# A change to a kernel

A Trainium2 kernel in Tile. Each change is traced through the code before it is run; then its result is given, and at the end why.

## The inputs

From the reference program:

~~~python
kernel_name = 'mk_prb_d2_jaxref_r8_5d6802'
~~~

The reference program's inputs, by name, type and shape:

~~~text
L0_attn_x: float32 [2, 512, 256]
L0_attn_rope_cache: float32 [512, 128]
L0_attn_position_ids: int32 [1, 512]
L0_attn_W_qkvz: float32 [256, 12288]
L0_attn_W_ba: float32 [256, 64]
L0_attn_conv_w: float32 [8192, 4]
L0_attn_dt_bias: float32 [32]
L0_attn_A_log: float32 [32]
L0_attn_norm_w: float32 [128]
L0_attn_W_out: float32 [4096, 256]
L0_ffn_w_gate_up: float32 [2048, 256]
L0_ffn_w_proj: float32 [256, 1024]
L1_attn_w_q: float32 [256, 256]
L1_attn_w_k: float32 [256, 64]
L1_attn_w_v: float32 [256, 64]
L1_attn_w_o: float32 [256, 256]
L1_attn_attn_norm_w: float32 [256]
L1_attn_moe_norm_w: float32 [256]
L1_attn_gate_w: float32 [256, 8]
L1_attn_w1: float32 [8, 256, 128]
L1_attn_w3: float32 [8, 256, 128]
L1_attn_w2: float32 [8, 128, 256]
L1_ffn_w1: float32 [1024, 256]
L1_ffn_b1: float32 [1024]
L1_ffn_w2: float32 [256, 1024]
L1_ffn_b2: float32 [256]
~~~

## The kernel

This version passes the check below. Parts that the changes do not touch are left out, as marked.

~~~python
import math
from contextlib import ExitStack, contextmanager, nullcontext
import numpy as np
import concourse.bass as bass
import concourse.tile as tile
from concourse import mybir
from concourse._compat import with_exitstack
F32 = mybir.dt.float32
F32R = mybir.dt.float32r
BF16 = mybir.dt.bfloat16
AF = mybir.ActivationFunctionType
ALU = mybir.AluOpType
AX = mybir.AxisListType
PSUM = bass.MemoryType.PSUM
DRAM = bass.MemoryType.DRAM
P = 128
D = 256
KD = D // P
B = 2
T = 512
N = B * T
HK = 16
HV = 32
NC = T // P
FF0 = 1024
FF1 = 1024
NH = 16
HD = 16
NE = 8
# ... lines 30 to 32 left out
class Pool:
    def __init__(self, g, pool):
        self.g, self.pool = g, pool
    def tile(self, shape, dtype, tag, name, bufs=None):
        t = self.pool.tile(shape, dtype, tag=tag, name=name, bufs=bufs) if bufs else self.pool.tile(shape, dtype, tag=tag, name=name)
        ring = self.g.rings.setdefault((id(self.pool), tag), [bufs or self.pool.bufs, []])
        ring[1].append(t.name)
        return t
def unit(nc):
    return nc.unit() if isinstance(nc, Plan) else nullcontext()
class Op:
    def __init__(self, engine):
        self.engine, self.calls, self.cost, self.lag = engine, [], 0.0, 0.0
        self.before = {}
class Recorder:
    def __init__(self, plan, engine, real):
        self.plan, self.engine, self.real = plan, engine, real
    def __getattr__(self, name):
        return lambda *args, **kwargs: self.plan.record(self.engine, name, getattr(self.real, name), args, kwargs)
class Plan:
    def __init__(self, g):
        self.g, self.ops, self.open, self.inside, self.last = g, [], None, 0, None
        self.seen, self.users = {}, {}
        for name, engine in (("tensor", "PE"), ("vector", "DVE"), ("scalar", "ACT"), ("gpsimd", "POOL"), ("sync", "SP")):
            setattr(self, name, Recorder(self, engine, getattr(g.real, name)))
    @contextmanager
    def unit(self):
        self.inside += 1
        yield
        self.inside -= 1
        if not self.inside:
            self.open = None
    def table(self, out, in_, func, **kw):
        op = self.scalar.activation(out, in_, func, **kw)
        if self.last:
            op.before.setdefault(self.last[0], False)
        if not self.last or self.last[1] != func:
            op.cost += 1290.0
        self.last = op, func
    def record(self, engine, name, call, args, kwargs):
        if self.inside and self.open and self.open.engine == engine:
            op = self.open
        else:
            op = Op(engine)
            self.ops.append(op)
        self.open = op if self.inside else None
        aps = [x for x in (*args, *kwargs.values()) if isinstance(x, bass.AP)]
        out = kwargs["out"] if "out" in kwargs else args[0]
        outs = [out] + [kwargs[k] for k in ("accum_out",) if k in kwargs]
        ins = [x for x in aps if not any(x is o for o in outs)]
        op.calls.append((call, args, kwargs))
        cost, lag = self.price(engine, name, out, ins, args, kwargs)
        op.cost += cost
        op.lag = max(op.lag, lag)
        for x in ins:
            self.touch(op, x, False)
        for x in outs:
            self.touch(op, x, True)
        return op
    def touch(self, op, x, writes):
        p, f = (0, 1), (0, 1)
        if x.space != DRAM:
            step, parts = x.ap[0]
            p0, f0 = divmod(x.offset, step)
            p = p0, p0 + parts
            if x.space != PSUM:
                f = f0, f0 + sum((n - 1) * s for s, n in x.ap[1:]) + 1
        past, kept = self.seen.get(x.name, ()), []
        for old in past:
            o, w, p1, f1 = old
            if p1[0] < p[1] and p[0] < p1[1] and f1[0] < f[1] and f[0] < f1[1] and o is not op:
                turns = writes or w or (x.space == PSUM and o.engine != op.engine)
                if turns and not (x.space == DRAM and writes and w):
                    op.before[o] = True
                if writes and x.space != DRAM and p[0] <= p1[0] and p1[1] <= p[1] and f[0] <= f1[0] and f1[1] <= f[1]:
                    continue
            kept.append(old)
        kept.append((op, writes, p, f))
        self.seen[x.name] = kept
        self.users.setdefault(x.name, {})[op] = None
    @staticmethod
    def price(engine, name, out, ins, args, kwargs):
        n = 1
        for s in out.shape[1:]:
            n *= s
        if name == "dma_start":
            return 480.0, 1000.0 + n * out.shape[0] * 4 / 115.0
        if engine == "PE":
            if name == "transpose":
                return 109.0, 250.0
            w, x = ins[0], ins[1]
            if w.dtype == F32R:
                return max(112.0, n / 2.2) + 14, 250.0
            side = max(w.shape[-1], x.shape[0])
            if side <= 32:
                return 32.0, 250.0
            if side <= 64:
                return 134.0, 250.0
            return 2 * max(n / 1.2 + 4, 107.0) * min(1.0, 1.16 * w.shape[-1] / P), 250.0
        psum = any(x.space == PSUM for x in (out, *ins))
        if engine == "DVE":
            if name == "transpose":
                return 464.0, 150.0
            if name == "scalar_tensor_tensor":
                return 125 + 1.04 * n, 150.0
            if name != "tensor_tensor" and not psum:
                return 65 + 0.66 * n, 150.0
            return 65 + 1.04 * n, 150.0
        if engine == "ACT":
            if "accum_out" in kwargs:
                return 366.0, 170.0
            scaled = any(isinstance(kwargs.get(k), bass.AP) for k in ("scale", "bias"))
            return 110 + 0.84 * n + 36 * scaled, 170.0
        if ALU.pow in args:
            return 160.0 * n + 340, 100.0
        if name == "affine_select":
            return 605.0, 125.0
        return 125 + 2.13 * n, 125.0
    def schedule(self):
        ops = self.ops
        place = {op: n for n, op in enumerate(ops)}
        for bufs, names in self.g.rings.values():
# ... lines 155 to 159 left out
        after = {op: [] for op in ops}
# ... lines 161 to 163 left out
        def gap(o, op):
            if not op.before[o] or o.engine == op.engine == "PE":
                return 0.0
            return min(o.lag, 115.0) if o.engine == op.engine else o.lag
# ... lines 168 to 191 left out
        return order
    def issue(self):
        with self.g.tc.manual_schedule():
            for op in self.schedule():
                for call, args, kwargs in op.calls:
                    call(*args, **kwargs)
def mm_group(nc, out, pairs):
    last = len(pairs) - 1
    with unit(nc):
        for n, (lhsT, rhs) in enumerate(pairs):
            nc.tensor.matmul(out, lhsT, rhs, start=n == 0, stop=n == last)
def split(nc, hi, lo, src, hi_engine=None, lo_engine=None):
    if hi_engine is None or hi_engine is nc.scalar:
        nc.scalar.copy(hi, src)
    else:
        hi_engine.tensor_copy(hi, src)
    (lo_engine or nc.gpsimd).tensor_tensor(lo, src, hi.bitcast(F32), ALU.subtract)
def mm_split(nc, out, pairs, start=True, stop=True):
    steps = []
    for (ah, al), (bh, bl) in pairs:
        if bl is not None:
            steps.append((ah, bl))
        steps.append((ah, bh))
        if al is not None:
            steps.append((al, bh))
    last = len(steps) - 1
    with unit(nc):
        for n, (lhsT, rhs) in enumerate(steps):
            nc.tensor.matmul(out, lhsT, rhs, start=start and n == 0, stop=stop and n == last)
def rsqrt(g, y, x):
    g.nc.gpsimd.tensor_tensor(y, x, g.half.to_broadcast(list(x.shape)), ALU.pow)
def token_layernorm(g, dst, src):
    nc = g.nc
    nt = src.shape[1]
    st = g.tmp.tile([P, nt, 6], F32, tag="bnst", name="bnst")
    mv = g.tmp.tile([P, nt, 2], F32, tag="bnmv", name="bnmv")
# ... lines 228 to 230 left out
    r = g.tmp.tile([P, nt], F32, tag="bnr", name="bnr")
# ... lines 232 to 235 left out
    return mv[:, :, 1], r
def channels(g, src, outs, tag="tr", seqs=range(B)):
    nc = g.nc
    for b in seqs:
        for k in range(KD):
            ps = g.psum(tag)
            for c in range(NC):
                nc.tensor.transpose(ps[:, c * P : (c + 1) * P], src[:, b * NC + c, k * P : (k + 1) * P], g.ident)
            outs(k, slice(b * T, (b + 1) * T), ps)
def ternary_groups(g, pool, wT, src, width, kt):
    nc = g.nc
    for k in range(kt):
        for c0 in range(0, width, T):
            w = min(T, width - c0)
            c = slice(c0, c0 + w)
            def t(name):
                return pool.tile([P, T], BF16, tag=name, name=name)[:, :w]
            raw = pool.tile([P, T], F32, tag="q_raw", name="q_raw", bufs=3)[:, :w]
# ... lines 254 to 267 left out
def ffn0(g, tp, table, acc, xh, xl, w_gu, w_proj):
    nc, tc = g.nc, g.tc
    nf, w = FF0 // P, 2 * P
    block = tp.tile([P, P], F32, tag="block", name="block", bufs=1)
    nc.sync.dma_start(out=block, in_=g.block)
    g.block64 = tp.tile([P, P], BF16, tag="blk", name="blk", bufs=1)
    nc.vector.tensor_copy(g.block64, block)
    guT = tp.tile([P, KD, 2 * FF0], F32R, tag="guT", name="guT", bufs=1)
    prT = tp.tile([P, nf, D], F32R, tag="prT", name="prT", bufs=1)
    ternary_groups(g, tp, guT, lambda k, c: w_gu[k * P : (k + 1) * P, c], 2 * FF0, KD)
    ternary_groups(g, tp, prT, lambda k, c: w_proj[k * P : (k + 1) * P, c], D, nf)
    def products():
        for n in range(N // w):
            t = slice(n * w, (n + 1) * w)
            hh = tp.tile([P, nf, w], F32R, tag="f0h", name="f0h")
            hl = tp.tile([P, nf, w], F32R, tag="f0l", name="f0l")
            tot = g.psum("lv")[0:1, :w]
            for f in range(nf):
# ... lines 286 to 289 left out
                h = tp.tile([P, w], F32, tag="f0s", name="f0s")
# ... lines 291 to 293 left out
                sq = tp.tile([P, w], F32, tag="f0q", name="f0q")
                nc.scalar.activation(sq, h, AF.Square)
                nc.tensor.matmul(tot, g.ones[:, 0:1], sq, start=f == 0, stop=f == nf - 1)
            r = tp.tile([1, w], F32, tag="f0r", name="f0r")
# ... lines 298 to 301 left out
            rc = tp.tile([P, 2], F32, tag="f0c", name="f0c")
# ... lines 303 to 312 left out
def gates(g, pool, table, xh, xl, w_ba, dt_bias, a_log):
    nc, tc = g.nc, g.tc
    nt = B * NC
    def keep(name):
        return pool.tile([P, nt, HV], F32, tag=name, name=name)
    beta, ngc, neg, kd, el = keep("beta"), keep("ngc"), keep("neg"), keep("kd"), keep("el")
    rows = g.dram.tile([B, 2, HV, T], F32, tag="rows", name="rows")
    with tc.tile_pool(name="gt", bufs=1) as tp:
        def t(name):
            return tp.tile([P, nt, HV], F32, tag=name, name=name)
        wba = tp.tile([P, KD, 2 * HV], F32, tag="wba", name="wba")
        nc.sync.dma_start(out=wba, in_=w_ba.rearrange("(k p) n -> p k n", p=P))
        wh = tp.tile([P, KD, 2 * HV], F32R, tag="wbah", name="wbah")
        wl = tp.tile([P, KD, 2 * HV], F32R, tag="wbal", name="wbal")
        split(nc, wh, wl, wba, lo_engine=nc.vector)
        dtb = tp.tile([P, HV], F32, tag="dtb", name="dtb")
        nc.sync.dma_start(out=dtb, in_=dt_bias.partition_broadcast(P))
        na = tp.tile([P, HV], F32, tag="na", name="na")
# ... lines 331 to 339 left out
        upper = tp.tile([P, P], F32, tag="upper", name="upper")
        after = tp.tile([P, P], F32, tag="after", name="after")
        nc.sync.dma_start(out=upper, in_=g.upper)
        nc.sync.dma_start(out=after, in_=g.after)
        def heads(x):
            return x.rearrange("p t (g r) -> p t g r", r=2)
# ... lines 346 to 352 left out
        table(e, e, AF.Ln, bias=g.one)
# ... lines 354 to 366 left out
        for b in range(B):
            for w, src in ((0, gc), (1, eg)):
                hc = tp.tile([P, HV, NC], F32, tag="hc", name="hc", bufs=2)
# ... lines 370 to 372 left out
                hr = tp.tile([P, P], F32, tag="hr", name="hr", bufs=2)
# ... lines 374 to 376 left out
def layer0(g, acc, a):
    nc, tc = g.nc, g.tc
    w_qkvz, w_out = a["w_qkvz"], a["w_out"]
    U = 2 * NC
    with ExitStack() as st:
        def pool(name, bufs, stack=st):
            return Pool(g, stack.enter_context(tc.tile_pool(name=name, bufs=bufs)))
        hp, wp, cp, yp, up = pool("split", 1), pool("gw", 1), pool("gc", 1), pool("gy", 2), pool("gu", 1)
        last = []
        def table(out, in_, func, **kw):
            if isinstance(nc, Plan):
                nc.table(out, in_, func, **kw)
                return
            with ExitStack() as after:
                while last:
                    after.enter_context(tc.issue_after(last.pop()))
                last.append(nc.scalar.activation(out, in_, func, **kw).ins)
        ff = st.enter_context(ExitStack())
        fp = pool("ff", 2, ff)
        xh = hp.tile([P, KD, N], F32R, tag="xh", name="xh")
        xl = hp.tile([P, KD, N], F32R, tag="xl", name="xl")
        xn = fp.tile([P, B * NC, D], F32, tag="f0h", name="xn0")
# ... lines 399 to 402 left out
        beta, ngc, neg, kd, el, rows = gates(g, cp, table, xh, xl, a["w_ba"], a["dt_bias"], a["a_log"])
        conv = cp.tile([P, 64, 4], F32, tag="conv", name="conv")
        nc.sync.dma_start(out=conv, in_=a["conv_w"])
        normw = cp.tile([P, 1], F32, tag="normw", name="normw")
        nc.sync.dma_start(out=normw, in_=a["norm_w"].unsqueeze(1))
        ws = {}
        def load(name, c0, width, bufs):
            pool = wp if name == "wk" else wl
            hi = pool.tile([P, KD, width], F32R, tag=f"{name}h", name=f"{name}h", bufs=bufs)
            lo = pool.tile([P, KD, width], F32R, tag=f"{name}l", name=f"{name}l", bufs=bufs)
            for c in range(0, width, 2 * P):
                raw = wp.tile([P, KD, 2 * P], F32, tag="raw", name="raw", bufs=2)
                nc.sync.dma_start(out=raw, in_=w_qkvz[:, c0 + c : c0 + c + 2 * P].rearrange("(k p) n -> p k n", p=P))
                split(nc, hi[:, :, c : c + 2 * P], lo[:, :, c : c + 2 * P], raw)
            ws[name] = hi, lo
        def convolved(name, group, b, dst):
            s = slice(b * T + group % 4 * P, b * T + (group % 4 + 1) * P)
            hi, lo = ws[name]
            ps = g.psum("mm")
            mm_split(nc, ps, [((xh[:, k, s], xl[:, k, s]), (hi[:, k, :], lo[:, k, :])) for k in range(KD)])
            tap = conv[:, group, :]
            nc.scalar.activation(dst, ps, AF.Identity, scale=tap[:, 3:4])
            for j in (1, 2, 3):
                nc.vector.scalar_tensor_tensor(dst[:, j:], ps[:, : T - j], tap[:, 3 - j : 4 - j], dst[:, j:], op0=ALU.mult, op1=ALU.add)
# ... lines 427 to 430 left out
        def chunk_rows(src):
            ps = g.psum("tr").rearrange("p (c d) -> p c d", c=NC)
            with unit(nc):
                for c in range(NC):
                    nc.tensor.transpose(ps[:, c, :], src[:, c * P : (c + 1) * P], g.ident)
            return ps
        def squares(dst, ps):
            with unit(nc):
                for c in range(NC):
                    nc.scalar.activation(ps[:, c, :], ps[:, c, :], AF.Square, accum_out=dst[:, c : c + 1])
        def started(h):
            seqs = heads[h] = [Seq() for b in range(B)]
            for b, s in enumerate(seqs):
                s.b, s.h, s.units = b, h, []
            return seqs
        def keys_pre(h, seqs):
            for s in seqs:
                s.k = yp.tile([P, T], F32, tag="k", name="k", bufs=7)
                convolved("wk", HK + h, s.b, s.k)
        def weights(h):
            if h + 2 < HK and (h + 2) % 4 == 0:
                load("wk", (HK // 4 + (h + 2) // 4) * 6 * P, T, 1)
            if h % 4 == 0:
                load("wq", h // 4 * 6 * P, T, 1)
            if h % 2 == 0:
                load("wv", (HK // 2 + h // 2) * 6 * P, T, 1)
            load("wz", h * 6 * P + T, 2 * P, 1)
        def decays(h, seqs):
            for s in seqs:
                b = s.b
                s.units = []
                for r in range(2):
                    u = Unit()
                    u.s, u.r, u.vh = s, r, 2 * h + r
                    u.e = up.tile([P, NC, P], F32, tag="e", name="e", bufs=12)
# ... lines 466 to 470 left out
        def keys_norm(h, seqs):
            for s in seqs:
                ps = chunk_rows(s.k)
                s.rows = yp.tile([P, NC, P], F32, tag="krows", name="krows", bufs=6)
                nc.scalar.copy(s.rows, ps)
                s.ss = up.tile([P, NC], F32, tag="kss", name="kss", bufs=6)
                squares(s.ss, ps)
        def keys_decay(h, seqs):
            for s in seqs:
                b = s.b
                cols = slice(b * NC, (b + 1) * NC)
                rk = up.tile([P, NC], F32, tag="rk", name="rk", bufs=2)
                r2 = up.tile([P, NC], F32, tag="r2", name="r2", bufs=2)
                s.rinv = up.tile([P, NC], F32, tag="rinv", name="rinv", bufs=6)
# ... lines 485 to 488 left out
                s.c = up.tile([P, NC, 2], F32, tag="cc", name="cc", bufs=6)
                s.nc = up.tile([P, NC, 2], F32, tag="ncc", name="ncc", bufs=6)
                s.ckd = up.tile([P, NC, 2], F32, tag="ckd", name="ckd", bufs=6)
# ... lines 492 to 500 left out
                s.nt = up.tile([P, U, P], F32, tag="nt", name="nt", bufs=4)
# ... lines 502 to 506 left out
        def base_load(seqs):
            scr = g.dram.tile([B, U, 4, 32, 32], F32, tag="scr1", name="scr1", bufs=2)
            for s in seqs:
                for m in range(4):
                    d = slice(32 * m, 32 * m + 32)
                    nc.sync.dma_start(out=scr[s.b, :, m].rearrange("u j i -> j u i"), in_=s.nt[d, :, d])
            nb = up.tile([P, 32, 32], F32, tag="nb", name="nb", bufs=1)
            for two in range(2):
                nc.sync.dma_start(out=nb[64 * two : 64 * two + 64].rearrange("p j i -> p (j i)"), in_=scr.rearrange("b u m j i -> (b u m) (j i)"))
            return nb
        def base(nb):
            xc = up.tile([P, 16, 32], F32, tag="xc", name="xc", bufs=1)
            nc.sync.dma_start(out=xc.rearrange("p q i -> p (q i)"), in_=g.eyes)
            tmp = up.tile([P, 136], F32, tag="xtmp", name="xtmp", bufs=1)
# ... lines 521 to 526 left out
            scr = g.dram.tile([B, U, 4, 16, 2, 32], F32, tag="scr2", name="scr2", bufs=2)
# ... lines 528 to 530 left out
        def inverse(h, seqs, scr):
# ... lines 532 to 542 left out
            for s in seqs:
                xt, x, nt = s.xt, s.x, s.nt
                s.a = ul.tile([P, U, 32], F32, tag="a", name="a32", bufs=2)
# ... lines 546 to 562 left out
            for s in seqs:
                s.a = ul.tile([P, U, 64], F32, tag="a", name="a64", bufs=2)
# ... lines 565 to 574 left out
        def queries(h, s):
            ps = g.psum("mm").rearrange("p (c i) -> p c i", c=NC)
            with unit(nc):
                for c in range(NC):
                    d = slice(c * P, (c + 1) * P)
                    nc.tensor.matmul(ps[:, c, :], s.k[:, d], s.q[:, d], start=True, stop=True)
            for u in s.units:
                nc.vector.tensor_tensor(u.e, u.e, ps, ALU.mult)
        def values(u):
            ps = chunk_rows(u.v)
            u.vb = ul.tile([P, NC, P], F32, tag="vb", name="vb", bufs=6)
            nc.vector.tensor_tensor(u.vb, ps, u.s.rinv.unsqueeze(2).to_broadcast([P, NC, P]), ALU.mult)
        def started_queries(s):
            s.qg = ul.tile([P, 2, T - P], F32, tag="qg", name="qg", bufs=2)
            nc.sync.dma_start(out=s.qg, in_=rows[s.b, 1, 2 * s.h : 2 * s.h + 2, P:].unsqueeze(0).to_broadcast([P, 2, T - P]))
            nc.gpsimd.tensor_tensor(s.qg, s.qg, s.q[:, P:].unsqueeze(1).to_broadcast([P, 2, T - P]), ALU.mult)
        def scan(s, c):
            t8 = s.b * NC + c
            d = slice(c * P, (c + 1) * P)
            def t2(name, bufs):
                return ul.tile([P, 2, P], F32, tag=name, name=name, bufs=bufs)
            def ps4():
                return g.psum("sc").rearrange("p (w r i) -> p w r i", w=2, r=2)
# ... lines 598 to 629 left out
        def finish(h, seqs):
            ps = g.psum("lv")
            for s in seqs:
                nc.scalar.activation(s.q, s.q, AF.Square, scale=math.sqrt(1e-6) * P)
                for u in s.units:
                    u.sq = ul.tile([P, T], F32, tag="vb", name="zsq", bufs=6)
# ... lines 636 to 644 left out
            rows = ul.tile([P, T], F32, tag="a", name="zrow", bufs=2)
# ... lines 646 to 651 left out
            tot = ul.tile([P, B, 2, NC], F32, tag="tot", name="tot", bufs=2)
# ... lines 653 to 655 left out
        def project(h, seqs, tot):
            f = ul.tile([P, B, 2, NC], F32, tag="ftok", name="ftok", bufs=2)
            flat = [x.rearrange("p b r c -> p (b r c)") for x in (f, tot)]
            rsqrt(g, *flat)
            return f
# ... lines 661 to 674 left out
        def out_weights(h):
            w = yl.tile([P, 2, D], F32, tag="wo", name="wo", bufs=2)
            nc.sync.dma_start(out=w, in_=w_out[h])
            nc.vector.tensor_scalar(w, w, normw, None, op0=ALU.mult)
            wo[h] = w
        def keys(h, seqs):
            if not seqs[0].units:
                decays(h, seqs)
            keys_norm(h, seqs)
            keys_decay(h, seqs)
            return base_load(seqs)
# ... lines 686 to 700 left out
        for n in range(nxt):
            x = zp.tile([P, U, P], F32, tag=f"xt{n}", name=f"xt{n}")
            nc.gpsimd.memset(x, 0.0)
            xts.append(x)
        for n in range(2):
            x = zp.tile([P, U, 64], F32, tag=f"xb{n}", name=f"xb{n}")
# ... lines 707 to 711 left out
        for h in range(HK):
# ... lines 713 to 716 left out
            for s in cur:
                s.q = vp.tile([P, T], F32, tag="q", name="q", bufs=4)
                convolved("wq", h, s.b, s.q)
                for u in s.units:
                    u.v = vp.tile([P, T], F32, tag="v", name="v", bufs=4)
# ... lines 722 to 730 left out
            for s in cur:
                t = slice(s.b * T, (s.b + 1) * T)
                s.z = yl.tile([P, 2, T], F32, tag="z", name="z", bufs=4)
# ... lines 734 to 765 left out
def top2(g, pool, table, index, hm, gw):
    nc = g.nc
    nt = B * NC
    ps = g.psum("mm")[:, : nt * NE].rearrange("p (t e) -> p t e", e=NE)
# ... lines 770 to 772 left out
    def te(name):
        return pool.tile([P, nt, NE], F32, tag=name, name=name)
    def t1(name):
        return pool.tile([P, nt], F32, tag=name, name=name)
    def over(x):
        return x.unsqueeze(2).to_broadcast([P, nt, NE])
# ... lines 779 to 785 left out
    def best(name):
        v, at, one, first = t1(f"{name}v"), te(f"{name}a"), te(f"{name}o"), t1(f"{name}f")
        nc.vector.tensor_reduce(v, p, AX.X, ALU.max)
        nc.vector.tensor_tensor(at, p, over(v), ALU.is_equal)
        nc.vector.scalar_tensor_tensor(at, at, -100.0, index.unsqueeze(1).to_broadcast([P, nt, NE]), op0=ALU.mult, op1=ALU.add)
        nc.vector.tensor_reduce(first, at, AX.X, ALU.min)
        nc.vector.tensor_tensor(one, at, over(first), ALU.is_equal)
        return v, one
# ... lines 794 to 801 left out
    c = pool.tile([P, NE, nt], F32, tag="gc", name="gcw")
    nc.vector.tensor_tensor(c.rearrange("p e t -> p t e"), o1, o2, ALU.add)
    pt = g.psum("mm")[: nt * NE, :P]
    nc.tensor.transpose(pt, c.rearrange("p e t -> p (e t)"), g.ident)
    cs = pool.tile([nt * NE, P], F32, tag="gcs", name="gcs")
    nc.vector.tensor_copy(cs, pt)
    rows = g.dram.tile([NE, N], F32, tag="erows", name="erows")
    nc.sync.dma_start(out=rows.rearrange("e (t p) -> (e t) p", p=P), in_=cs)
    return rows
def layer1(g, out, acc, a):
    nc, tc = g.nc, g.tc
    nt, nf = B * NC, FF1 // P
    with ExitStack() as st:
        def pool(name, bufs=1, stack=st, **kw):
            return stack.enter_context(tc.tile_pool(name=name, bufs=bufs, **kw))
        wp, cp, sp = pool("l1w"), pool("l1"), pool("l1s", 2)
        last = []
        def table(out, in_, func, **kw):
            with tc.issue_after(last.pop()) if last else nullcontext():
                last.append(nc.scalar.activation(out, in_, func, **kw).ins)
        def const(name):
            c = wp.tile([P, CONSTS[name].shape[1]], F32, tag=name, name=name)
            nc.sync.dma_start(out=c, in_=getattr(g, name))
            return c
        def column(name, src, k):
            c = wp.tile([P, k], F32, tag=name, name=name)
            nc.sync.dma_start(out=c, in_=src.rearrange("(k p) -> p k", p=P))
            return c
        def loaded(pool, name, src, shape):
            hi = pool.tile([P, *shape], F32R, tag=f"{name}h", name=f"{name}h")
            lo = pool.tile([P, *shape], F32R, tag=f"{name}l", name=f"{name}l")
            for n in range(shape[0]):
                raw = pool.tile([P, *shape[1:]], F32, tag=f"{name}r", name=f"{name}r", bufs=2)
                nc.sync.dma_start(out=raw, in_=src(n))
                split(nc, hi[:, n], lo[:, n], raw)
            return hi, lo
        def ternary_whole(dst, src, kt, width):
            n = kt * width
            raw = wp.tile([P, kt, width], F32, tag="x2", name="tw")
            nc.sync.dma_start(out=raw, in_=src.rearrange("(k p) n -> p k n", p=P))
            f = raw.rearrange("p a b -> p (a b)")
            ab = wp.tile([P, n], BF16, tag="twa", name="twa")
            s = sp.tile([P, 1], F32, tag="tws", name="tws")
# ... lines 845 to 847 left out
            hi = sp.tile([P, 1], F32, tag="twh", name="twh")
            lo = sp.tile([P, 1], F32, tag="twl", name="twl")
# ... lines 850 to 853 left out
        f1 = wp.tile([P, KD, FF1], F32R, tag="f1", name="f1")
        f2 = wp.tile([P, nf, D], F32R, tag="f2", name="f2")
        ternary_whole(f1, a["f1"], KD, FF1)
        ternary_whole(f2, a["f2"], nf, D)
        wqkv = wp.tile([P, KD, D + 8 * HD], F32, tag="wqkv", name="wqkv")
        nc.sync.dma_start(out=wqkv, in_=a["w_qkv"].rearrange("(k p) n -> p k n", p=P))
        anw = column("anw", a["anorm_w"], KD)
        wqh = wp.tile([P, KD, D + 8 * HD], F32R, tag="wqh", name="wqh")
        wql = wp.tile([P, KD, D + 8 * HD], F32R, tag="wql", name="wql")
# ... lines 863 to 868 left out
        b2s = wp.tile([P, D], F32, tag="b2s", name="b2s")
# ... lines 870 to 873 left out
        cmask = wp.tile([P, P], BF16, tag="cmask", name="cmask")
        nc.vector.tensor_copy(cmask, below)
        identb = wp.tile([P, P], BF16, tag="identb", name="identb")
        nc.vector.tensor_copy(identb, g.ident)
        xn = cp.tile([P, nt, D], F32, tag="xn1", name="xn1")
        xh = cp.tile([P, KD, N], F32R, tag="xh1", name="xh1")
        xl = cp.tile([P, KD, N], F32R, tag="xl1", name="xl1")
        at = st.enter_context(ExitStack())
        ap = pool("l1a", 1, at)
        qs = [ap.tile([P, NH // 2, T], F32R, tag=f"qs{b}", name=f"qs{b}") for b in range(B)]
        ks = [ap.tile([P, 2, 4, T], F32R, tag=f"ks{b}", name=f"ks{b}") for b in range(B)]
        v = ap.tile([P, nt, 4, 32], F32, tag="v", name="v")
        nc.gpsimd.memset(v[:, :, :, HD : HD + 1], 1.0)
        nc.gpsimd.memset(v[:, :, :, HD + 1 :], 0.0)
        for b in range(B):
            nc.gpsimd.memset(ks[b][64:, 0].bitcast(F32), 0.0)
            nc.gpsimd.memset(ks[b][:64, 1].bitcast(F32), 0.0)
        qt = at.enter_context(ExitStack())
        qp = pool("l1q", 1, qt)
        q3s, k3s = [], []
        for n in range(2):
            q3 = qp.tile([P, NH, 64], F32R, tag=f"q3{n}", name=f"q3{n}")
            k3 = qp.tile([P, 4, 2, 64], F32R, tag=f"k3{n}", name=f"k3{n}")
            nc.gpsimd.memset(q3[:, :, 48:].bitcast(F32), 0.0)
            nc.gpsimd.memset(k3[:, :, :, 50:].bitcast(F32), 0.0)
            nc.gpsimd.memset(k3[:, :, :, 48:50].bitcast(F32), -1.0)
            q3s.append(q3)
            k3s.append(k3)
        def normed(b):
            i0 = b * NC
            i = slice(i0, i0 + NC)
            var, r0 = token_layernorm(g, xn[:, i], acc[:, i])
            channels(g, xn, lambda k, t, ps: split(nc, xh[:, k, t], xl[:, k, t], ps, lo_engine=nc.vector), "mm", [b])
            r = sp.tile([P, NC], F32, tag="rms1", name="rms1")
            nc.vector.tensor_tensor(r, r0, r0, ALU.mult)
            nc.vector.tensor_tensor(r, r, var, ALU.mult)
            nc.vector.tensor_scalar(r, r, 1e-5, None, op0=ALU.add)
            rsqrt(g, r, r)
            ar = qp.tile([P, NC, 2, 8], F32, tag="ar", name="ar", bufs=2)
            for w, x in ((0, cos), (1, sin)):
                nc.vector.tensor_tensor(ar[:, :, w, :], x, r.unsqueeze(2).to_broadcast([P, NC, 8]), ALU.mult)
            for c in range(NC):
                nc.vector.tensor_tensor(acc[:, i0 + c, :], acc[:, i0 + c, :], b2s, ALU.add)
            return r, ar
        def qkv(b, c, r, ar):
            i = b * NC + c
            t, tc_ = slice(i * P, (i + 1) * P), slice(c * P, (c + 1) * P)
            q3, k3 = q3s[i % 2], k3s[i % 2]
            ps = g.psum("mm")[:, : D + 8 * HD]
            mm_split(nc, ps, [((xh[:, k, t], xl[:, k, t]), (wqh[:, k, :], wql[:, k, :])) for k in range(KD)])
            nc.scalar.activation(v[:, i, :, :HD], ps[:, D + 4 * HD :].rearrange("p (h d) -> p h d", d=HD), AF.Identity, scale=r[:, c : c + 1])
            x = ps[:, : D + 4 * HD].rearrange("p (h i two) -> p h i two", two=2, i=8)
            nh = NH + 4
            xc = qp.tile([P, nh, 8, 2], F32, tag="xc", name="xc", bufs=2)
            xs = qp.tile([P, nh, 8, 2], F32, tag="xs", name="xs", bufs=2)
            for dst, w in ((xc, 0), (xs, 1)):
                nc.vector.tensor_tensor(dst, x, ar[:, c, w, :].unsqueeze(1).unsqueeze(3).to_broadcast([P, nh, 8, 2]), ALU.mult)
            nc.gpsimd.tensor_tensor(xc[:, :, :, 0], xc[:, :, :, 0], xs[:, :, :, 1], ALU.subtract)
            nc.gpsimd.tensor_tensor(xc[:, :, :, 1], xc[:, :, :, 1], xs[:, :, :, 0], ALU.add)
            rot = xc.rearrange("p h i two -> p h (i two)")
            qr, kr = rot[:, :NH], rot[:, NH:]
            nc.scalar.copy(q3[:, :, :HD], qr)
            nc.scalar.copy(q3[:, :, HD : 2 * HD], qr)
            nc.vector.tensor_tensor(q3[:, :, 2 * HD : 3 * HD], qr, q3[:, :, :HD].bitcast(F32), ALU.subtract)
            kr2 = kr.unsqueeze(2).to_broadcast([P, 4, 2, HD])
            nc.scalar.copy(k3[:, :, :, :HD], kr2)
            nc.scalar.copy(k3[:, :, :, 2 * HD : 3 * HD], kr2)
            nc.vector.tensor_tensor(k3[:, :, :, HD : 2 * HD], kr2, k3[:, :, :, :HD].bitcast(F32), ALU.subtract)
            for n0, src in ((0, q3), (4, q3), (None, k3)):
                pt = g.psum("tr").rearrange("p (n t) -> p n t", n=4)
                s = src.rearrange("p a b -> p (a b)") if src is q3 else src.rearrange("p a b c -> p (a b c)")
                for n in range(4):
                    m = (n0 or 0) + n
                    nc.tensor.transpose(pt[:, n, :], s[:, m * P : (m + 1) * P].bitcast(F32), g.ident)
                if n0 is None:
                    nc.scalar.copy(ks[b][:64, 0, :, tc_], pt[:64])
                    nc.vector.tensor_copy(ks[b][64:, 1, :, tc_], pt[64:])
                elif n0:
                    nc.vector.tensor_copy(qs[b][:, n0 : n0 + 4, tc_], pt)
                else:
                    nc.scalar.copy(qs[b][:, n0 : n0 + 4, tc_], pt)
        def ffn1(n):
            w = 2 * P
            t = slice(n * w, (n + 1) * w)
            hh = cp.tile([P, nf, w], F32R, tag="f1h", name="f1h")
            hl = cp.tile([P, nf, w], F32R, tag="f1l", name="f1l")
            for f in range(0, nf, 2):
                ps = g.psum("mm").rearrange("p (f t) -> p f t", f=2)
                h = sp.tile([P, 2, w], F32, tag="f1g", name="f1g")
                for k2 in range(2):
                    c = slice((f + k2) * P, (f + k2 + 1) * P)
                    mm_split(nc, ps[:, k2, :], [((f1[:, k, c], None), (xh[:, k, t], xl[:, k, t])) for k in range(KD)])
                for k2 in range(2):
                    table(h[:, k2, :], ps[:, k2, :], AF.Gelu, bias=b1s[:, f + k2 : f + k2 + 1])
                split(nc, hh[:, f : f + 2, :], hl[:, f : f + 2, :], h, hi_engine=nc.gpsimd, lo_engine=nc.vector)
            ps = g.psum("mm").rearrange("p (c d) -> p c d", c=2)
            for c in range(2):
                d = slice(c * P, (c + 1) * P)
                mm_split(nc, ps[:, c, :], [((hh[:, f, d], hl[:, f, d]), (f2[:, f, :], None)) for f in range(nf)])
            i = slice(2 * n, 2 * n + 2)
            nc.vector.tensor_tensor(acc[:, i, :], ps, acc[:, i, :], ALU.add)
        def maxima(b, kv):
            m = aq.tile([P, NC, 4], F32, tag="m", name="m")
            mp = aq.tile([P, NC, 4, 2], F32R, tag="mp", name="mp")
            for c in range(NC):
                w = (c + 1) * P
                for h4 in range(4):
                    ps = g.psum("lv")[:, :w]
                    nc.tensor.matmul(ps, qs[b][:, 2 * kv + h4 // 2, c * P : w], ks[b][:, h4 % 2, kv, :w], start=True, stop=True)
                    nc.vector.tensor_tensor_reduce(ps, ps, causal[:, T - w :], 1.0, -3e38, ALU.add, ALU.max, m[:, c, h4 : h4 + 1])
            nc.gpsimd.tensor_copy(mp[:, :, :, 0], m)
            nc.gpsimd.tensor_tensor(mp[:, :, :, 1], m, mp[:, :, :, 0].bitcast(F32), ALU.subtract)
            pt = g.psum("lv")[:8]
            for c in range(NC):
                nc.tensor.transpose(pt[:, c * P : (c + 1) * P], mp[:, c].rearrange("p h w -> p (h w)").bitcast(F32), g.ident)
            mt = aq.tile([8, T], F32R, tag="mt", name="mt")
            nc.scalar.copy(mt, pt)
            for hh in range(2):
                for w in range(2):
                    p = 64 * hh + 48 + w
                    nc.sync.dma_start(out=qs[b][p : p + 1, 2 * kv : 2 * kv + 2, :].bitcast(F32), in_=mt[2 * hh + w :: 4, :].bitcast(F32))
        def attention(b, kv, ao):
            po = g.psum("sc")
            for j in range(NC):
                w = T - j * P
                per = T // w
                e = aq.tile([P, 4, T], F32, tag="e1", name="e1")[:, :, :w]
                for h0 in range(0, 4, per):
                    ps = g.psum("tr")[:, : per * w].rearrange("p (h t) -> p h t", h=per)
                    for h4 in range(h0, h0 + per):
                        nc.tensor.matmul(ps[:, h4 - h0, :], ks[b][:, h4 % 2, kv, j * P : (j + 1) * P], qs[b][:, 2 * kv + h4 // 2, j * P :], start=h4 == h0, stop=False)
                    nc.tensor.matmul(ps[:, :, :P], identb, cmask.unsqueeze(1).to_broadcast([P, per, P]), start=False, stop=True)
                    table(e[:, h0 : h0 + per, :], ps, AF.Exp)
                with ExitStack() as after:
                    for h4 in (3, 2, 1, 0):
                        m = nc.tensor.matmul(po[32 * h4 : 32 * h4 + 32, j * P :], v[:, b * NC + j, kv, :], e[:, h4, :], start=j == 0, stop=j == NC - 1)
                        after.enter_context(tc.issue_after(m.ins))
            os = aq.tile([P, T], F32, tag="os", name="os")
            nc.vector.tensor_copy(os, po)
            pt = g.psum("mm").rearrange("p (c h d) -> p c h d", c=NC, d=32)
            for c in range(NC):
                nc.tensor.transpose(pt[:, c].rearrange("p h d -> p (h d)"), os[:, c * P : (c + 1) * P], g.ident)
            rs = aq.tile([P, NC, 4], F32, tag="rs", name="rs")
            nc.vector.reciprocal(rs, pt[:, :, :, HD])
            for c in range(NC):
                d = ao[:, c, kv * 4 * HD : (kv + 1) * 4 * HD].rearrange("p (h d) -> p h d", d=HD)
                nc.vector.tensor_tensor(d, pt[:, c, :, :HD], rs[:, c, :].unsqueeze(2).to_broadcast([P, 4, HD]), ALU.mult)
        def attended(b, ao):
            aoh = aq.tile([P, KD, T], F32R, tag="aoh", name="aoh", bufs=1)
            aol = aq.tile([P, KD, T], F32R, tag="aol", name="aol", bufs=1)
            for k in range(KD):
                pt = g.psum("mm")
                for c in range(NC):
                    nc.tensor.transpose(pt[:, c * P : (c + 1) * P], ao[:, c, k * P : (k + 1) * P], g.ident)
                split(nc, aoh[:, k, :], aol[:, k, :], pt, lo_engine=nc.vector)
            for c in range(0, NC, 2):
                ps = g.psum("mm").rearrange("p (c d) -> p c d", c=2)
                for n in range(2):
                    d = slice((c + n) * P, (c + n + 1) * P)
                    mm_split(nc, ps[:, n, :], [((aoh[:, k, d], aol[:, k, d]), (woh[:, k, :], wol[:, k, :])) for k in range(KD)])
                i = slice(b * NC + c, b * NC + c + 2)
                nc.vector.tensor_tensor(x2[:, i, :], ps, xn[:, i, :], ALU.add)
# ... lines 1036 to 1039 left out
        qt.close()
        aq = pool("l1b", 2, at)
        x2 = wp.tile([P, nt, D], F32, tag="x2", name="x2")
        ffn1(0)
        ffn1(1)
        groups = [(b, kv) for b in range(B) for kv in range(4)]
        ahead = 2
        aos = [aq.tile([P, NC, D], F32, tag="ao", name="ao") for b in range(B)]
        for n in range(len(groups) + ahead):
            if n < len(groups):
                maxima(*groups[n])
            if n >= ahead:
                b, kv = groups[n - ahead]
                attention(b, kv, aos[b])
                if kv == 3:
                    attended(b, aos[b])
        at.close()
        mp, mq = pool("l1m"), pool("l1n", 2)
        gwh, gwl = loaded(mp, "gw", lambda n: a["gate_w"][n * P : (n + 1) * P, :], [KD, NE])
        w1h, w1l = loaded(mp, "w1", lambda n: a["w1"][n].rearrange("(k p) i -> p k i", p=P), [NE, KD, P])
        w3h, w3l = loaded(mp, "w3", lambda n: a["w3"][n].rearrange("(k p) i -> p k i", p=P), [NE, KD, P])
        w2h, w2l = loaded(mp, "w2", lambda n: a["w2"][n], [NE, D])
        r2 = sp.tile([P, nt], F32, tag="rms", name="rms")
        for i in range(nt):
            j = sp.tile([P, D], F32, tag="junk", name="junk")
# ... lines 1065 to 1068 left out
        mh = mp.tile([P, KD, N], F32R, tag="mh", name="mh")
        ml = mp.tile([P, KD, N], F32R, tag="ml", name="ml")
# ... lines 1071 to 1073 left out
        def weighted(k, t, ps):
            nc.scalar.activation(mh[:, k, t], ps, AF.Identity, scale=mnw[:, k : k + 1])
            nc.vector.scalar_tensor_tensor(ml[:, k, t], ps, mnw[:, k : k + 1], mh[:, k, t].bitcast(F32), op0=ALU.mult, op1=ALU.subtract)
        channels(g, hm, weighted, "mm")
        rows = top2(g, mp, table, index, (mh, ml), (gwh, gwl))
        ffn1(2)
        ffn1(3)
        for b in range(B):
# ... lines 1082 to 1084 left out
            for e in range(NE):
                cw = mq.tile([P, T], F32, tag="cw", name="cw")
# ... lines 1087 to 1090 left out
                x = mq.tile([P, T], F32, tag="f1g", name="ea")
# ... lines 1092 to 1094 left out
                ah = mq.tile([P, T], F32R, tag="eh", name="eh")
                al = mq.tile([P, T], F32R, tag="el", name="el")
# ... lines 1097 to 1100 left out
            for c in range(NC):
                i = b * NC + c
                o = mq.tile([P, D], F32, tag="o", name="o")
                nc.vector.tensor_tensor(o, pos[c // 2][:, c % 2, :], acc[:, i, :], ALU.add)
                nc.sync.dma_start(out=out[i * P : (i + 1) * P, :], in_=o)
@with_exitstack
def tile_two_layers(ctx: ExitStack, tc: tile.TileContext, a, out):
    nc = tc.nc
    g = Ctx()
    g.nc, g.real, g.tc, g.rings = nc, nc, tc, {}
    cp = ctx.enter_context(tc.tile_pool(name="const", bufs=1))
    xp = ctx.enter_context(tc.tile_pool(name="acts", bufs=1))
    g.tmp = ctx.enter_context(tc.tile_pool(name="tmp", bufs=2))
    g.dram = Pool(g, ctx.enter_context(tc.tile_pool(name="dram", bufs=1, space=DRAM)))
    nt = B * NC
    acc = xp.tile([P, nt, D], F32, tag="acc", name="acc")
    nc.sync.dma_start(out=acc, in_=a["x"].rearrange("(t p) d -> p t d", p=P))
    at, first = 0, sum(c.shape[1] for n, c in CONSTS.items() if n in FIRST)
    allc = cp.tile([P, first], F32, tag="allc", name="allc")
    nc.sync.dma_start(out=allc, in_=a["consts"][:, :first])
    for n, c in CONSTS.items():
        w = c.shape[1]
        setattr(g, n, allc[:, at : at + w] if n in FIRST else a["consts"][:, at : at + w])
        at += w
    for n, v in (("eps5", 1e-5), ("eps6", 1e-6), ("eps_f32", float(np.finfo(np.float32).eps)), ("one", 1.0), ("half", -0.5)):
        c = cp.tile([P, 1], F32, tag=n, name=n)
        nc.vector.memset(c, v)
        setattr(g, n, c)
    pp = Pool(g, ctx.enter_context(tc.tile_pool(name="psum", bufs=2, space=PSUM)))
    g.psum = lambda tag: pp.tile([P, T], F32, tag=tag, name=tag, bufs=2)
    layer0(g, acc, a)
    layer1(g, out, acc, a)
# ... lines 1133 to 1150 left out
def _rope():
    half = HD // 2
    inv = (np.float32(1.0) / np.float32(10000.0) ** (np.arange(half, dtype=np.float32) / np.float32(half))).astype(np.float32)
    ang = np.arange(T, dtype=np.float32)[:, None] * inv[None, :]
    t = np.stack([np.cos(ang), np.sin(ang)])
    return t.reshape(2, NC, P, half).transpose(2, 0, 1, 3).reshape(P, -1)
CONSTS = _consts()
FIRST = ("ident", "ones")
# ... lines 1159 to 1186 left out
def kernel(**inputs):
# ... lines 1188 to 1190 left out
    arrays, args = {}, {}
    for name, v in _layout(inputs).items():
        arrays[f"in_{name}"] = v
        args[name] = nc.dram_tensor(f"in_{name}", v.shape, mybir.dt.from_np(v.dtype), kind="ExternalInput").ap()
    out = nc.dram_tensor("out_0", (N, D), F32, kind="ExternalOutput").ap()
# ... lines 1196 to 1201 left out
~~~

## The check

Each version is built for the chip and then run in the instruction-level simulator with its race detector on. The run must end, and the outputs must be finite and agree with the reference within bounds. A version can fail by a data race, a semaphore race, a deadlock, NaN or inf, wrong values, a read of memory that it has not written, or a refusal by the build. The simulator fills memory that was never written with NaN and refuses most reads of bytes that still belong to an earlier tile. Tile gives a tile its slot at its first write; tiles of one tag take their slots in the order in which the code first writes them, while other ready work may be reordered; a deadlock over slots is found when the kernel is built.

## Change 1, to the kernel above

~~~diff
--- before.py
+++ after.py
@@ -37,6 +37,7 @@
         t = self.pool.tile(shape, dtype, tag=tag, name=name, bufs=bufs) if bufs else self.pool.tile(shape, dtype, tag=tag, name=name)
         ring = self.g.rings.setdefault((id(self.pool), tag), [bufs or self.pool.bufs, []])
         ring[1].append(t.name)
+        self.g.rows[t.name] = math.prod(shape[1:])
         return t
 def unit(nc):
     return nc.unit() if isinstance(nc, Plan) else nullcontext()
@@ -79,6 +80,8 @@
         aps = [x for x in (*args, *kwargs.values()) if isinstance(x, bass.AP)]
         out = kwargs["out"] if "out" in kwargs else args[0]
         outs = [out] + [kwargs[k] for k in ("accum_out",) if k in kwargs]
+        if name == "tensor_tensor_reduce":
+            outs.append(args[-1])
         ins = [x for x in aps if not any(x is o for o in outs)]
         op.calls.append((call, args, kwargs))
         cost, lag = self.price(engine, name, out, ins, args, kwargs)
@@ -93,8 +96,9 @@
         p, f = (0, 1), (0, 1)
         if x.space != DRAM:
             step, parts = x.ap[0]
-            p0, f0 = divmod(x.offset, step)
-            p = p0, p0 + parts
+            row = self.g.rows.get(x.name, step)
+            p0, f0 = divmod(x.offset, row)
+            p = p0, p0 + (parts - 1) * (step // row) + 1
             if x.space != PSUM:
                 f = f0, f0 + sum((n - 1) * s for s, n in x.ap[1:]) + 1
         past, kept = self.seen.get(x.name, ()), []
@@ -813,12 +817,22 @@
     nt, nf = B * NC, FF1 // P
     with ExitStack() as st:
         def pool(name, bufs=1, stack=st, **kw):
-            return stack.enter_context(tc.tile_pool(name=name, bufs=bufs, **kw))
+            return Pool(g, stack.enter_context(tc.tile_pool(name=name, bufs=bufs, **kw)))
         wp, cp, sp = pool("l1w"), pool("l1"), pool("l1s", 2)
         last = []
         def table(out, in_, func, **kw):
+            if isinstance(nc, Plan):
+                nc.table(out, in_, func, **kw)
+                return
             with tc.issue_after(last.pop()) if last else nullcontext():
                 last.append(nc.scalar.activation(out, in_, func, **kw).ins)
+        def planned():
+            nonlocal nc
+            nc = g.nc = Plan(g)
+        def issued():
+            nonlocal nc
+            nc.issue()
+            nc = g.nc = g.real
         def const(name):
             c = wp.tile([P, CONSTS[name].shape[1]], F32, tag=name, name=name)
             nc.sync.dma_start(out=c, in_=getattr(g, name))
@@ -888,12 +902,11 @@
         for b in range(B):
             nc.gpsimd.memset(ks[b][64:, 0].bitcast(F32), 0.0)
             nc.gpsimd.memset(ks[b][:64, 1].bitcast(F32), 0.0)
-        qt = at.enter_context(ExitStack())
-        qp = pool("l1q", 1, qt)
+        aq = pool("l1b", 2, at)
         q3s, k3s = [], []
         for n in range(2):
-            q3 = qp.tile([P, NH, 64], F32R, tag=f"q3{n}", name=f"q3{n}")
-            k3 = qp.tile([P, 4, 2, 64], F32R, tag=f"k3{n}", name=f"k3{n}")
+            q3 = aq.tile([P, NH, 64], F32R, tag="ao", name="q3")
+            k3 = aq.tile([P, 4, 2, 64], F32R, tag="os", name="k3")
             nc.gpsimd.memset(q3[:, :, 48:].bitcast(F32), 0.0)
             nc.gpsimd.memset(k3[:, :, :, 50:].bitcast(F32), 0.0)
             nc.gpsimd.memset(k3[:, :, :, 48:50].bitcast(F32), -1.0)
@@ -909,7 +922,7 @@
             nc.vector.tensor_tensor(r, r, var, ALU.mult)
             nc.vector.tensor_scalar(r, r, 1e-5, None, op0=ALU.add)
             rsqrt(g, r, r)
-            ar = qp.tile([P, NC, 2, 8], F32, tag="ar", name="ar", bufs=2)
+            ar = aq.tile([P, NC, 2, 8], F32, tag="ar", name="ar", bufs=2)
             for w, x in ((0, cos), (1, sin)):
                 nc.vector.tensor_tensor(ar[:, :, w, :], x, r.unsqueeze(2).to_broadcast([P, NC, 8]), ALU.mult)
             for c in range(NC):
@@ -924,8 +937,8 @@
             nc.scalar.activation(v[:, i, :, :HD], ps[:, D + 4 * HD :].rearrange("p (h d) -> p h d", d=HD), AF.Identity, scale=r[:, c : c + 1])
             x = ps[:, : D + 4 * HD].rearrange("p (h i two) -> p h i two", two=2, i=8)
             nh = NH + 4
-            xc = qp.tile([P, nh, 8, 2], F32, tag="xc", name="xc", bufs=2)
-            xs = qp.tile([P, nh, 8, 2], F32, tag="xs", name="xs", bufs=2)
+            xc = aq.tile([P, nh, 8, 2], F32, tag="mt", name="xc")
+            xs = aq.tile([P, nh, 8, 2], F32, tag="e1", name="xs")
             for dst, w in ((xc, 0), (xs, 1)):
                 nc.vector.tensor_tensor(dst, x, ar[:, c, w, :].unsqueeze(1).unsqueeze(3).to_broadcast([P, nh, 8, 2]), ALU.mult)
             nc.gpsimd.tensor_tensor(xc[:, :, :, 0], xc[:, :, :, 0], xs[:, :, :, 1], ALU.subtract)
@@ -984,8 +997,9 @@
             nc.gpsimd.tensor_copy(mp[:, :, :, 0], m)
             nc.gpsimd.tensor_tensor(mp[:, :, :, 1], m, mp[:, :, :, 0].bitcast(F32), ALU.subtract)
             pt = g.psum("lv")[:8]
-            for c in range(NC):
-                nc.tensor.transpose(pt[:, c * P : (c + 1) * P], mp[:, c].rearrange("p h w -> p (h w)").bitcast(F32), g.ident)
+            with unit(nc):
+                for c in range(NC):
+                    nc.tensor.transpose(pt[:, c * P : (c + 1) * P], mp[:, c].rearrange("p h w -> p (h w)").bitcast(F32), g.ident)
             mt = aq.tile([8, T], F32R, tag="mt", name="mt")
             nc.scalar.copy(mt, pt)
             for hh in range(2):
@@ -1000,19 +1014,20 @@
                 e = aq.tile([P, 4, T], F32, tag="e1", name="e1")[:, :, :w]
                 for h0 in range(0, 4, per):
                     ps = g.psum("tr")[:, : per * w].rearrange("p (h t) -> p h t", h=per)
-                    for h4 in range(h0, h0 + per):
-                        nc.tensor.matmul(ps[:, h4 - h0, :], ks[b][:, h4 % 2, kv, j * P : (j + 1) * P], qs[b][:, 2 * kv + h4 // 2, j * P :], start=h4 == h0, stop=False)
-                    nc.tensor.matmul(ps[:, :, :P], identb, cmask.unsqueeze(1).to_broadcast([P, per, P]), start=False, stop=True)
+                    with unit(nc):
+                        for h4 in range(h0, h0 + per):
+                            nc.tensor.matmul(ps[:, h4 - h0, :], ks[b][:, h4 % 2, kv, j * P : (j + 1) * P], qs[b][:, 2 * kv + h4 // 2, j * P :], start=h4 == h0, stop=False)
+                        nc.tensor.matmul(ps[:, :, :P], identb, cmask.unsqueeze(1).to_broadcast([P, per, P]), start=False, stop=True)
                     table(e[:, h0 : h0 + per, :], ps, AF.Exp)
-                with ExitStack() as after:
-                    for h4 in (3, 2, 1, 0):
-                        m = nc.tensor.matmul(po[32 * h4 : 32 * h4 + 32, j * P :], v[:, b * NC + j, kv, :], e[:, h4, :], start=j == 0, stop=j == NC - 1)
-                        after.enter_context(tc.issue_after(m.ins))
+                with unit(nc):
+                    for h4 in range(4):
+                        nc.tensor.matmul(po[32 * h4 : 32 * h4 + 32, j * P :], v[:, b * NC + j, kv, :], e[:, h4, :], start=j == 0, stop=j == NC - 1)
             os = aq.tile([P, T], F32, tag="os", name="os")
             nc.vector.tensor_copy(os, po)
             pt = g.psum("mm").rearrange("p (c h d) -> p c h d", c=NC, d=32)
-            for c in range(NC):
-                nc.tensor.transpose(pt[:, c].rearrange("p h d -> p (h d)"), os[:, c * P : (c + 1) * P], g.ident)
+            with unit(nc):
+                for c in range(NC):
+                    nc.tensor.transpose(pt[:, c].rearrange("p h d -> p (h d)"), os[:, c * P : (c + 1) * P], g.ident)
             rs = aq.tile([P, NC, 4], F32, tag="rs", name="rs")
             nc.vector.reciprocal(rs, pt[:, :, :, HD])
             for c in range(NC):
@@ -1037,9 +1052,8 @@
             n = normed(b)
             for c in range(NC):
                 qkv(b, c, *n)
-        qt.close()
-        aq = pool("l1b", 2, at)
         x2 = wp.tile([P, nt, D], F32, tag="x2", name="x2")
+        planned()
         ffn1(0)
         ffn1(1)
         groups = [(b, kv) for b in range(B) for kv in range(4)]
@@ -1053,12 +1067,14 @@
                 attention(b, kv, aos[b])
                 if kv == 3:
                     attended(b, aos[b])
+        issued()
         at.close()
         mp, mq = pool("l1m"), pool("l1n", 2)
         gwh, gwl = loaded(mp, "gw", lambda n: a["gate_w"][n * P : (n + 1) * P, :], [KD, NE])
         w1h, w1l = loaded(mp, "w1", lambda n: a["w1"][n].rearrange("(k p) i -> p k i", p=P), [NE, KD, P])
         w3h, w3l = loaded(mp, "w3", lambda n: a["w3"][n].rearrange("(k p) i -> p k i", p=P), [NE, KD, P])
         w2h, w2l = loaded(mp, "w2", lambda n: a["w2"][n], [NE, D])
+        planned()
         r2 = sp.tile([P, nt], F32, tag="rms", name="rms")
         for i in range(nt):
             j = sp.tile([P, D], F32, tag="junk", name="junk")
@@ -1103,14 +1119,15 @@
                 o = mq.tile([P, D], F32, tag="o", name="o")
                 nc.vector.tensor_tensor(o, pos[c // 2][:, c % 2, :], acc[:, i, :], ALU.add)
                 nc.sync.dma_start(out=out[i * P : (i + 1) * P, :], in_=o)
+        issued()
 @with_exitstack
 def tile_two_layers(ctx: ExitStack, tc: tile.TileContext, a, out):
     nc = tc.nc
     g = Ctx()
-    g.nc, g.real, g.tc, g.rings = nc, nc, tc, {}
+    g.nc, g.real, g.tc, g.rings, g.rows = nc, nc, tc, {}, {}
     cp = ctx.enter_context(tc.tile_pool(name="const", bufs=1))
     xp = ctx.enter_context(tc.tile_pool(name="acts", bufs=1))
-    g.tmp = ctx.enter_context(tc.tile_pool(name="tmp", bufs=2))
+    g.tmp = Pool(g, ctx.enter_context(tc.tile_pool(name="tmp", bufs=2)))
     g.dram = Pool(g, ctx.enter_context(tc.tile_pool(name="dram", bufs=1, space=DRAM)))
     nt = B * NC
     acc = xp.tile([P, nt, D], F32, tag="acc", name="acc")
~~~

### Trace

1. The diff, in order.
- `Pool.tile` records `self.g.rows[t.name] = math.prod(shape[1:])`.
- `record` adds `args[-1]` to the outputs of `tensor_tensor_reduce`.
- `touch` derives partition ranges from `row` instead of `step`.
- `layer1.pool` returns a `Pool`; `table` gets a `Plan` branch; `planned` and `issued` are new.
- Pool `l1q` is gone. `l1b` opens earlier; q3, k3, xc, xs move to tags `ao`, `os`, `mt`, `e1`; `ar` goes to `l1b`.
- `unit` wraps the transposes in `maxima` and the matmuls and transposes in `attention`; the chain of `issue_after` on the `po` matmuls goes.
- Two planned regions: ffn1(0) through attention, then the `rms` code through the output DMA.
- `g.rows` starts as a dict; `g.tmp` becomes a `Pool`.

2. Does every name exist before use? `g.real, g.tc, g.rings, g.rows` are set before the first `Pool`. `nonlocal nc` binds the `nc` of `layer1`, assigned by `nc, tc = g.nc, g.tc`. `normed`, `ffn1`, `maxima`, `attention`, `attended` and `weighted` read that cell at call time; `channels`, `rsqrt` and `top2` read `g.nc`, which is set along with it. Both paths see the same object.

3. Do the tile calls fit `Pool.tile(self, shape, dtype, tag, name, bufs=None)`? Every printed call in `layer1` and `top2` gives `tag=` and `name=`. `loaded` gives `bufs=2`, which is accepted. The names `q3`, `k3` now repeat across n = 0, 1; layer 0 repeats names such as `"k"` with `bufs=7` while `seen` and `users` are keyed by `x.name`, so tile names are distinct there.

4. Tag sharing in `l1b`, bufs 2.
- `ao`: q3 is 16·64·4 = 4096 B, ao is 4·256·4 = 4096 B. First writes are q3, q3, ao0, ao1.
- `os`: k3 is 4·2·64·4 = 2048 B, os is 2048 B.
- `mt`: xc is 20·8·2·4 = 1280 B, mt is 2048 B per partition.
- `e1`: xs is 1280 B, e is 8192 B.

No slot grows. q3 and k3 stay live through eight `qkv` calls, and neither `ao` nor `os` is written during those, so two slots suffice. xc and xs rotate: call 2 takes the slot of call 0, whose last readers are `k3[..]` copies of call 0. Nothing in call 0 depends on call 2. The only added space is `ar`, 2·4·2·8·4 = 512 B, against `l1q` disappearing; growth is small.

5. Stale bytes in the reused slots? ao is read in `attended` after kv = 3; each kv writes columns kv·64..kv·64+63 for four c, so all 256 columns are filled. os is fully written by `tensor_copy(os, po)`. For e, j = 3 gives w = 128, per = 4, one pass h0 = 0; j = 0 gives w = 512, per = 1, four passes. All `[:, :, :w]` is written before the `po` matmuls. mt has 8 rows, all copied from `pt`. No unwritten byte is read.

6. `touch`. Why `row`? `mt[2 * hh + w :: 4, :]` has a first step of 4·512 = 2048 with 2 partitions. For hh = 1, w = 1 the offset is 3·512 = 1536: `divmod(1536, 512)` = (3, 0), p = (3, 3 + 1·4 + 1) = (3, 8), which contains rows 3 and 7. For the ordinary `qs[b][p : p + 1, 2*kv : 2*kv+2]`, row = 8·512 = 4096; p0 = 48, range (48, 49), f from 1024·kv for 1024 elements. Tiles of raw pools (`acc`, `allc`) fall back to `step`, giving the old formula. The F32R to F32 bitcasts keep the element size, so row counts stay right.

7. Ordering in `maxima`. The scores read `qs[b][:, 2*kv + h4//2, ...]`; the four DMAs later write partitions 48, 49, 112, 113 of it. Read first, then write: `turns` is true, `before[o] = True`. The attention matmuls read p (0, 128) of the same columns, overlap the DMA writes, and so follow them. The reduce passes `ps` as both `args[0]` and `args[1]`; by identity it is only an output, but a write is ordered against every overlapping access. `m[:, c, h4:h4+1]` is now an output, so `gpsimd.tensor_copy(mp.., m)` waits for all 16 columns. Without that hunk the copy could have been planned early; with it the edge exists.

8. PSUM accumulation under planning. `ps` in `attention`: one unit holds its score matmuls plus the mask matmul, so they issue contiguously; only h4 == h0 has `start`, which clears the bank's bits, and the rest overwrite disjoint columns or add the mask. Could `po` lose a partial sum? Units j = 0..3 all touch `po` with f = (0, 1), so each later unit has an edge from the earlier one. For j = 0 all 512 columns of each quadrant are started; j = 3 adds on columns 384..511. The Trainium skill states that a `first_mm` clears only the quadrants written, and that PE matmuls complete in program order. Reversing h4 from 3..0 to 0..3 changes nothing, since the four write disjoint quadrants.

9. `ffn1` holds two groups in one bank, k2 = 0 then 1. Each `mm_split` is one unit, so group 0 ends before group 1 starts; the second `start` clears bits and leaves data. The `table` reads follow through the PSUM edge. `channels` and `attended` transposes are not units, but successive writes of one PSUM tile are ordered and nothing accumulates.

10. `price` operands: `ins[0], ins[1]` exist for each matmul; `identb` and `cmask` broadcast are both inputs. `tensor_tensor_reduce` on DVE reaches the psum branch. Recorder calls return an `Op`; the only `.ins` uses printed are in `table`, after the early return, and the attention one is deleted.

11. Can the slot rings make a cycle? In plan 1 each tile of tags m, mp, mt, e1, os, rs, f1h, f1l, f1g and of the PSUM tags has its last user recorded before the tile `bufs` later is first used; `po` (tag sc, two slots) is one per group. Program order is then a valid order. x2 shares `wp` tag `x2` with two earlier `tw` tiles, consumed before the plan. `schedule` is partly left out; it already meets rings holding tiles from outside a plan, as `g.psum` is a shared `Pool`.

12. Across plans: `issued()` precedes `at.close()`, so all l1a and l1b accesses are emitted before those pools close. The second `issued()` stands inside the `with`, before `mp` and `mq` close. The DRAM tile `rows` is written then read by `cw`; `turns` is true and it is not write-write, so an edge exists. The two plans see different `seen` tables, but plan 1 is issued wholly before plan 2 is traced, and Tile makes its own semaphores from the accesses. Expert lines and the `rms` lines are left out and not judged.

13. Removed ordering: only `issue_after` edges on one PE queue, replaced by the unit order. Closing `l1q` is replaced by slot releases of the same tags.

14. Weighing: no printed line gives a fault. The riskiest access is the reduce's output `m`, read by GpSimd in a planned order; `outs.append(args[-1])` closes it. Next is the strided `mt` read, closed by `divmod(x.offset, row)`. Remaining doubt sits in the unseen schedule and expert lines. The forecast is that the version passes.

Verdict before the run: it passes the check (chance of passing: 77 in 100).

### Result

The version passed the check.

## Why change 1 passed

A near version read memory that it had not written, or went out of bounds:

~~~text
RuntimeError: Attempt to read data for sbuf tensor mt_14215 (id: 1582) accessed memory that's potentially conflicting with
  - z_3704 (line 37, id: 1413)
  - z_3796 (line 37, id: 1461)
  - xc_14101 (line 37, id: 1561)
~~~

From that version to this one:

~~~diff
--- before.py
+++ after.py
@@ -38,4 +38,5 @@
         ring = self.g.rings.setdefault((id(self.pool), tag), [bufs or self.pool.bufs, []])
         ring[1].append(t.name)
+        self.g.rows[t.name] = math.prod(shape[1:])
         return t
 def unit(nc):
@@ -96,6 +97,7 @@
         if x.space != DRAM:
             step, parts = x.ap[0]
-            p0, f0 = divmod(x.offset, step)
-            p = p0, p0 + parts
+            row = self.g.rows.get(x.name, step)
+            p0, f0 = divmod(x.offset, row)
+            p = p0, p0 + (parts - 1) * (step // row) + 1
             if x.space != PSUM:
                 f = f0, f0 + sum((n - 1) * s for s, n in x.ap[1:]) + 1
@@ -1123,5 +1125,5 @@
     nc = tc.nc
     g = Ctx()
-    g.nc, g.real, g.tc, g.rings = nc, nc, tc, {}
+    g.nc, g.real, g.tc, g.rings, g.rows = nc, nc, tc, {}, {}
     cp = ctx.enter_context(tc.tile_pool(name="const", bufs=1))
     xp = ctx.enter_context(tc.tile_pool(name="acts", bufs=1))
~~~

The easiest place to break is the read `mt[2 * hh + w :: 4, :]` in the four DMAs of `maxima`. `touch` must link each DMA to `nc.scalar.copy(mt, pt)`, because inside a plan the calls are reordered by these edges.

The copy covers partitions 0 to 8 and elements 0 to 512. Each DMA's first step is 4·512 = 2048. The near version divided by that step: offsets 0, 512, 1024 and 1536 all gave partition range (0, 2), with element ranges starting at 0, 512, 1024 and 1536. Only the first overlaps the copy, so three of the four DMAs got no edge from the copy and could be placed before it. The message shows such a read: `mt_14215` meets bytes of `xc_14101`, an earlier tile of tag `mt`, and of `z_3704` and `z_3796`. Which of the three DMAs it was is not printed.

Here `row` is `math.prod(shape[1:])` = 512, so `divmod(x.offset, row)` gives (0, 0) to (3, 0), and `p0 + (parts - 1) * (step // row) + 1` gives ranges (0, 5) to (3, 8). All overlap the copy, and all four edges exist.

The rule comes from the code: a planned order rests on the overlaps `touch` computes. The refusal of foreign bytes is the message's.

On a chip. No chip run of this version is shown, and a pass in the simulator leaves that open.

The trace in hindsight. The forecast was right. Step 6 decided it: its range (3, 8) for offset 1536 recounts correctly, though it did not work out what the old formula gave, which is where three edges vanish. Step 13 is false in "only `issue_after` edges on one PE queue": inside a plan `table` also returns before its ACT `issue_after`, replaced by `op.before.setdefault(self.last[0], False)`. Step 4 is false for `xs` where it names `k3[..]` copies as the last readers: the last reader of `xs` is the GpSimd `ALU.add` into `xc[:, :, :, 1]`, and the slot argument stands without it. Step 11 leans on the left-out lines of `schedule`, and step 12's `cw` edge on left-out lines; the pass shows that the build found no deadlock and the simulator no race in this version. The distinct tile names assumed in step 3 fit the numbered names in the message.

To carry over. When calls are reordered by a hand-written overlap test, compute the ranges for a partition-strided slice such as `x[a::4, :]` and check that they meet those of the write that fills the tile.
